# A change to a kernel

A Trainium2 kernel in raw Bass. Each change is traced through the code before it is run; then its result is given, and at the end why.

## The inputs

From the reference program:

~~~python
kernel_name = 'mk_seq_postln_d1_jaxref_r8_41e9c8'
~~~

The reference program's inputs, by name, type and shape:

~~~text
L0_attn_x: float32 [1, 2048, 128]
L0_attn_Wq: float32 [128, 128]
L0_attn_Wk: float32 [128, 128]
L0_attn_Wv: float32 [128, 128]
L0_ffn_wqkv: float32 [2, 128, 1536]
L0_ffn_q_scale: float32 [2, 64]
L0_ffn_k_scale: float32 [2, 64]
L0_ffn_wo: float32 [2, 512, 128]
L0_ffn_ln_g: float32 [2, 128]
L0_ffn_ln_b: float32 [2, 128]
L0_ffn_w1: float32 [2, 128, 682]
L0_ffn_b1: float32 [2, 682]
L0_ffn_w2: float32 [2, 341, 128]
L0_ffn_b2: float32 [2, 128]
~~~

## The kernel

This version passes the check below. Parts that the changes do not touch are left out, as marked.

~~~python
import concourse.bass as bass
from concourse import mybir
from contextlib import ExitStack
import numpy as np
P = 128
N = 2048
TILES = N // P
D = 128
DEPTH = 2
HEADS = 8
DH = 64
PAIRS = HEADS // 2
# ... lines 13 to 16 left out
GROUP = 512
GROUPS = N // GROUP
NEG = -3.0e38
EPS = 1e-5
HALVES = ((0, 64), (64, 128))
def build(nc, x, w_qkv1, rope1, w_qkv, q_scale, k_scale, w_o, ln_g, ln_b, w_1, b_1, w_2, b_2, xpos, out):
# ... lines 23 to 26 left out
    AX = mybir.AxisListType
    ctx = ExitStack()
    with ctx:
        def sb(name, shape, dt=F):
            return ctx.enter_context(nc.sbuf_tensor(name, shape, dt))
        def sem(name):
            return ctx.enter_context(nc.semaphore(name))
        ident = sb("ident", [P, P])
# ... lines 35 to 53 left out
        x_tok = flat[:, 0:N].rearrange("p (t d) -> p t d", d=D)
        w1st = flat[:, N:N + 5 * P].rearrange("p (a e) -> p a e", a=5)
        qk_all = sb("qk_all", [P, TILES, 2 * HEADS, DH])
        arena = qk_all[:].rearrange("p t h d -> p (t h d)")
        rope = arena[:, 0:2 * N].rearrange("p (a n) -> p a n", a=2)
        xt, qt, kt = (arena[:, N * a:N * (a + 1)] for a in (2, 3, 4))
        v1 = arena[:, 5 * N:6 * N].rearrange("p (t d) -> p t d", d=D)
        vx = arena[0:1, 6 * N:7 * N].rearrange("p (t d) -> p t d", d=D)
        rope_tmp = arena[:, 7 * N:7 * N + 2 * GROUP].rearrange("p (a n) -> p a n", a=2)
# ... lines 63 to 67 left out
        bias = sb("bias", [P, 2])
# ... lines 69 to 77 left out
        pbuf = big[:, 0:2 * N].rearrange("p (u n) -> p u n", u=2)
        ptb = big[:, 2 * N:2 * N + 1024].rearrange("p (b n) -> p b n", b=2)
        ptx = big[:, 2 * N + 1024:2 * N + 1152]
        sq = big[:, 0:2048].rearrange("p (u n) -> p u n", u=2)
        qn, ts, tc = (big[:, 1024 * a:1024 * (a + 1)].rearrange("p (h d) -> p h d", d=DH) for a in (0, 1, 2))
        qr, sc, pt2 = (big[:, 1024 * a:1024 * (a + 1)] for a in (2, 3, 4))
# ... lines 84 to 88 left out
        ot = sb("ot", [P, PAIRS, P])
        smax = sb("smax", [P, 8])
        ssum = sb("ssum", [P, 8])
# ... lines 92 to 94 left out
        rs = qk_all[:, 2:4, :, :].rearrange("p t h d -> p (t h d)")
        hn = qk_all[:, 4:6, :, :].rearrange("p t h d -> p (t h d)")
        sqf = qk_all[:, 6:8, :, :].rearrange("p t h d -> p (t h d)")
        ge = qk_all[:, 8:10, :, :].rearrange("p t h d -> p (t h d)")
        gu = qk_all[:, 10:12, :, :].rearrange("p t h d -> p (t h d)")
# ... lines 100 to 114 stand in the diff
        s_hs, s_proj, s_sq, s_qs, s_vsv, s_ks, s_ss = [sem(n) for n in (
            "hs_staged", "qkv_in_psum", "squared", "q_saved", "v_saved", "k_saved", "sumsq_made")]
# ... lines 117 to 124 stand in the diff
        s_vst = [sem("v_staged_0"), sem("v_staged_1")]
        s_cp, s_hc, s_sqf, s_vp2, s_ln, s_rs, s_hr, s_hn = [sem(n) for n in (
            "centred_in_psum", "centred_saved", "centred_squared", "var_in_psum", "var_log", "rstd_row", "hn_scaled", "hn_made")]
        s_g, s_a, s_ge, s_gu, s_y2, s_xf = [sem(n) for n in (
            "gate_in_psum", "value_in_psum", "gelu_made", "gated", "ffn_y", "ffn_out")]
        s_fs, s_ft, s_fo, s_out = sem("final_sum"), sem("final_in_psum"), sem("final_normed"), sem("out_written")
        def after(eng, semaphore, value):
            if not isinstance(value, int) or value > 0:
                eng.wait_ge(semaphore, value)
        def tiles_in_pairs(eng, first, loop_from, loop_to, last, step):
            for t in range(first, loop_from):
                step(t, t % 2)
            with eng.Fori(loop_from // 2, loop_to // 2) as pair:
                for u in range(2):
                    step(2 * pair + u, u)
            for t in range(loop_to, last):
                step(t, t % 2)
        def staged(l, t, u):
            layer = 16 * (3 * TILES // 2 - (1 - u))
# ... lines 144 to 158 stand in the diff
            for s, v in enumerate((q_scale, k_scale)):
                for l in range(DEPTH):
                    sp.dma_start(qkscale[:, l, s, :], v[l:l + 1, :].to_broadcast([P, DH])).then_inc(s_tab, 16)
            for l in range(DEPTH):
                sp.dma_start(wo[:, l], w_o[l].rearrange("(g p) n -> p g n", p=P)).then_inc(s_wrest, 16)
                sp.dma_start(w1[:, l], w_1[l]).then_inc(s_wrest, 16)
                for j, (c, m) in enumerate(CHUNKS):
                    sp.dma_start(w2[0:m, l, j, :], w_2[l, c:c + m, :]).then_inc(s_wrest, 16)
                    for ag in range(2):
                        sp.dma_start(b1[0:m, l, ag, j:j + 1],
# ... lines 169 to 176 stand in the diff
                    sp.dma_start(v_dram[bass.ds(t, 1)].rearrange("o p n -> p (o n)"), v_tmp[:, u, :]).then_inc(s_vout[u], 16)
                tiles_in_pairs(sp, 0, 2, TILES, TILES, write_v)
                for u in range(2):
                    sp.wait_ge(s_vout[u], 8 * TILES * (l + 1))
                def stage(t, u):
                    T = TILES * l + t
                    after(sp, s_pv, T - 1)
                    sp.dma_start(vs[:, u, :], v_dram[bass.ds(t, 1)].rearrange("o p n -> p (o n)")).then_inc(s_vst[u], 16)
                    sp.dma_start(vm[0:64, u, :], v_dram[bass.ds(t, 1), 0:64].rearrange("o p n -> p (o n)")).then_inc(s_vst[u], 16)
                    if not (isinstance(t, int) and t == 0):
                        sp.dma_start(vm[64:128, u, :], v_dram[bass.ds(t - 1, 1), 64:128].rearrange("o p n -> p (o n)")).then_inc(s_vst[u], 16)
                tiles_in_pairs(sp, 0, 2, TILES, TILES, stage)
            for j in range(GROUPS):
                sp.wait_ge(s_fo, 4 * (j + 1))
                sp.dma_start(out.rearrange("b (t p) d -> p (b t) d", p=P)[:, 4 * j:4 * j + 4, :],
                             y_out[:, 4 * j:4 * j + 4, :]).then_inc(s_out, 16)
            sp.wait_ge(s_out, 16 * GROUPS)
        @block.gpsimd
        def _(pool):
            g = nc.gpsimd
            steps = [0]
            def chain(ins):
                steps[0] += 1
                ins.then_inc(s_cchain, 1)
                pool.wait_ge(s_cchain, steps[0])
            chain(g.memset(ident[:], 0.0))
            chain(g.affine_select(out=ident[:], in_=ident[:], compare_op=ALU.not_equal, fill=1.0, base=0,
                                  pattern=[[-1, P]], channel_multiplier=1))
            chain(g.tensor_copy(ident_bf[:], ident[:]))
# ... lines 206 to 209 left out
            chain(g.tensor_scalar(centre[:], ident[:], -1.0 / D, None, ALU.add))
            for m in (mask2, mask2_first):
                chain(g.memset(m[:], 0.0))
                for a, b in HALVES:
# ... lines 214 to 226 left out
            for l in range(DEPTH):
                if l == 0:
                    pool.wait_ge(s_tab, 16 * 8)
                src = xa if l else x0
                if l:
                    pool.wait_ge(s_xf, 2 * GROUPS * l)
                else:
                    pool.wait_ge(s_x0, 2 * GROUPS)
                def stage_h(t, u):
                    T = TILES * l + t
                    after(pool, s_proj, 3 * (T - 1))
# ... lines 238 to 242 left out
                    for h in range(2):
                        o, i = slice(32 * h, 32 * h + 32), slice(32 * (1 - h), 32 * (1 - h) + 32)
# ... lines 245 to 247 left out
                tiles_in_pairs(pool, 0, 2, TILES, TILES, stage_h)
                pool.wait_ge(s_scaled, 3 * TILES * (l + 1))
                def front(t, T):
                    pool.wait_ge(s_qn, T + 1)
                    after(pool, s_tt, 2 * T)
                    g.tensor_tensor(tc.rearrange("p (s h) d -> p s h d", s=2), qn.rearrange("p (s h) d -> p s h d", s=2),
                                    scaled[:, 0, :, bass.ds(t, 1), :].to_broadcast([P, 2, HEADS, DH]),
                                    ALU.mult).then_inc(s_tc, 1)
                def step(t, u):
                    T = TILES * l + t
                    if not (isinstance(t, int) and t + 1 >= TILES):
                        front(t + 1, T + 1)
                    if not (isinstance(t, int) and t < 0):
                        pool.wait_ge(s_inv, T + 1)
                        after(pool, s_pt, 2 * (T - 1))
                        g.tensor_tensor(pr[:, u, :].rearrange("p (b k) -> p b k", b=8), sc.rearrange("p (b k) -> p b k", b=8),
                                        sinv[:, :, None].to_broadcast([P, 8, P]), ALU.mult).then_inc(s_pn, 1)
                tiles_in_pairs(pool, -1, 2, TILES - 2, TILES, step)
        @block.tensor
# ... lines 267 to 298 stand in the diff
                for c in range(0, n, 512):
                    m = min(512, n - c)
                    mm(ps[:, c // 512, 0:m], qt[:, P * i:P * (i + 1)], kt[:, c:c + m], start=True,
                       stop=c // 512 not in masked, skip_group_check=True)
                ins = mm(ps[:, d // 512, d % 512:d % 512 + P], ident_bf[:], mask1[:, 0:P], start=False, stop=True, skip_group_check=True)
# ... lines 304 to 349 stand in the diff
                pe.wait_ge(s_ln1, t + 1)
                ins = tr(ps[:, t // 4, P * (t % 4):P * (t % 4 + 1)], x_tok[:, t, :], ident[:])
                if t % 4 == 3:
                    ins.then_inc(s_x0p, 1)
            for l in range(DEPTH):
                pe.wait_ge(s_wqkv, 16)
                if l == 0:
                    pe.wait_ge(s_x0, 2 * GROUPS)
                def project(t, u):
                    T = TILES * l + t
                    pe.wait_ge(s_hs, T + 1)
                    after(pe, s_vsv, T - 1)
                    after(pe, s_ks, T - 1)
                    for a in range(3):
                        mm(ps[:, 3 * u + a, :], hs[:, u, :], wqkv[:, l, INNER * a:INNER * (a + 1)], start=True, stop=True).then_inc(s_proj, 1)
                tiles_in_pairs(pe, 0, 2, TILES, TILES, project)
# ... lines 366 to 372 stand in the diff
                        for g in range(PAIRS):
# ... lines 374 to 380 stand in the diff
                           start=True, stop=False, skip_group_check=True)
                    pe.wait_ge(s_kev, T + 1)
                    pe.wait_ge(s_qev, T + 1)
                    even = kring[:, :, 0:4:3, :] if u == 0 else kring[:, :, 1:3, :]
                    odd = kring[:, :, u:u + 3:2, :]
                    for g in range(PAIRS):
                        for w, keys in enumerate((even, odd)):
                            c = 256 * (g % 2) + P * w
                            ins = mm(ps[:, 2 + g // 2, c:c + P], qbd[:, g, w].rearrange("p h q -> p (h q)"), keys[:, g],
                                     start=False, stop=True, skip_group_check=True)
                    ins.then_inc(s_s, 1)
                def outputs(t, T, u):
                    pe.wait_ge(s_pn, T + 1)
                    after(pe, s_xb, 2 * T)
                    for b in range(2):
                        for a in range(4):
                            c = 512 * b + P * a
                            ins = tr(ps[:, 4 + b, P * a:P * (a + 1)], pr[:, u, c:c + P], ident[:])
                        ins.then_inc(s_pt, 1)
                    pe.wait_ge(s_vst[u], staged(l, t, u))
                    after(pe, s_oe, 2 * T)
                    for b in range(2):
                        pe.wait_ge(s_pte, 2 * T + b + 1)
                        for a in range(4):
                            g, w = 2 * b + a // 2, a % 2
                            c = 512 * b + P * a
# ... lines 407 to 423 stand in the diff
                        pe.wait_ge(s_xb, 2 * (TILES * l + 4 * j + 4))
                        if j >= 2:
                            pe.wait_ge(s_sqf, J - 1)
                            pe.wait_ge(s_hc, J - 1)
                        mm(ps[:, j % 2, :], centre[:], xb[:, GROUP * j:GROUP * (j + 1)], start=True, stop=True).then_inc(s_cp, 1)
                    if j:
                        J = GROUPS * l + j - 1
                        pe.wait_ge(s_sqf, J + 1)
                        mm(ps[:, 2 + j - 1, :], average[:], sqf[:, GROUP * (j - 1):GROUP * j], start=True, stop=True).then_inc(s_vp2, 1)
                pe.wait_ge(s_ln, l + 1)
                for j in range(GROUPS):
                    J = GROUPS * l + j
                    pe.wait_ge(s_hn, J + 1)
                    for c, (o, m) in enumerate(CHUNKS):
                        after(pe, s_gu, 3 * (J - 1) + c + 1)
                        mm(ps[0:m, 2 * c, :], w1[:, l, HID + o:HID + o + m], hn[:, GROUP * j:GROUP * (j + 1)],
                           start=True, stop=True).then_inc(s_g, 1)
                        mm(ps[0:m, 2 * c + 1, :], w1[:, l, o:o + m], hn[:, GROUP * j:GROUP * (j + 1)],
                           start=True, stop=True).then_inc(s_a, 1)
                    after(pe, s_xf, 2 * J)
                    for c, (o, m) in enumerate(CHUNKS):
                        pe.wait_ge(s_gu, 3 * J + c + 1)
                        ins = mm(ps[:, 6, :], w2[0:m, l, c, :], gu[0:m, GROUP * c:GROUP * (c + 1)],
                                 start=c == 0, stop=c == len(CHUNKS) - 1)
                    ins.then_inc(s_y2, 1)
            for t in range(TILES):
                pe.wait_ge(s_fs, 2 * (t // 4 + 1))
                ins = tr(ps[:, t // 4, P * (t % 4):P * (t % 4 + 1)], fin[:, P * t:P * (t + 1)], ident[:])
                if t % 4 == 3:
                    ins.then_inc(s_ft, 1)
        @block.scalar
        def _(act):
            act_fn = nc.scalar.activation
# ... lines 457 to 480 stand in the diff
                        act.wait_ge(s_t1, ends1[i - 2])
# ... lines 482 to 489 stand in the diff
                act.wait_ge(s_x0p, j + 1)
                act_fn(x0[0:64, GROUP * j:GROUP * (j + 1)], ps[0:64, j, :], ACT.Copy).then_inc(s_x0, 1)
            for l in range(DEPTH):
                def project(t, u):
                    T = TILES * l + t
                    qk = qk_all[:, bass.ds(t, 1), :, :].rearrange("p o h d -> p (o h d)")
                    act.wait_ge(s_proj, 3 * T + 1)
                    after(act, s_ss, T - 1)
                    act_fn(sq[:, u, 0:INNER], ps[:, 3 * u, :], ACT.Square).then_inc(s_sq, 1)
                    act_fn(qk[:, 0:INNER], ps[:, 3 * u, :], ACT.Copy).then_inc(s_qs, 1)
                    act.wait_ge(s_proj, 3 * T + 3)
                    after(act, s_vout[u], 8 * (T - u))
                    act_fn(v_tmp[:, u, :], ps[:, 3 * u + 2, :],
                           ACT.Copy).then_inc(s_vsv, 1)
                    act.wait_ge(s_ks, T + 1)
                    act_fn(sq[:, u, INNER:2 * INNER], qk[:, INNER:2 * INNER], ACT.Square).then_inc(s_sq, 1)
                tiles_in_pairs(act, 0, 2, TILES, TILES, project)
                act.wait_ge(s_nm, l + 1)
                act_fn(ssm[:], ssm[:], ACT.Sqrt).then_inc(s_nq, 1)
                def transposed(t, T, u):
                    act.wait_ge(s_tt, 2 * T + 1)
                    act_fn(kring[:, :, u:u + 3:2, :], ps[:, 0, :].rearrange("p (g a k) -> p g a k", g=PAIRS, a=2),
                           ACT.Copy).then_inc(s_kev, 1)
                    act.wait_ge(s_tt, 2 * T + 2)
                    for h, (a, b) in enumerate(HALVES):
                        ins = act_fn(qbd[a:b, :, :, h, :], ps[a:b, 1, :].rearrange("p (g w q) -> p g w q", g=PAIRS, w=2), ACT.Copy)
# ... lines 516 to 540 stand in the diff
                    J = GROUPS * l + j
                    act.wait_ge(s_cp, J + 1)
                    act_fn(hc[:, GROUP * j:GROUP * (j + 1)], ps[:, j % 2, :], ACT.Copy).then_inc(s_hc, 1)
                    act_fn(sqf[:, GROUP * j:GROUP * (j + 1)], ps[:, j % 2, :], ACT.Square).then_inc(s_sqf, 1)
                act.wait_ge(s_vp2, GROUPS * (l + 1))
                act_fn(rs, ps[:, 2:6, :].rearrange("p b n -> p (b n)"), ACT.Ln, bias=eps[:, 0:1]).then_inc(s_ln, 1)
                act.wait_ge(s_ln, l + 1)
                act_fn(rs, rs, ACT.Exp, scale=-0.5).then_inc(s_rs, 1)
                for j in range(GROUPS):
                    J = GROUPS * l + j
                    for c, (o, m) in enumerate(CHUNKS):
                        act.wait_ge(s_g, 3 * J + c + 1)
                        after(act, s_gu, 3 * (J - 1) + c + 1)
                        act_fn(ge[0:m, GROUP * c:GROUP * (c + 1)], ps[0:m, 2 * c, :], ACT.Gelu,
                               bias=b1[0:m, l, 1, c:c + 1]).then_inc(s_ge, 1)
            act.wait_ge(s_ve, 2)
            act_fn(std[:], std[:], ACT.Sqrt).then_inc(s_sd, 1)
        @block.vector
# ... lines 559 to 573 stand in the diff
                    v.tensor_tensor(dst[:, part], rope_tmp[:, 0, :], rope_tmp[:, 1, :], ALU.add).then_inc(s_qkt, 1)
            def maximum1(i):
                dve.wait_ge(s_s1, i + 1)
                after(dve, s_e1, i - 1)
                v.tensor_reduce(nmax[:, i % 2:i % 2 + 1], ps[:, 0:4, :].rearrange("p b n -> p (b n)")[:, 0:keys1(i)],
                                AX.X, ALU.max, negate=True).then_inc(s_m1, 1)
                dve.wait_ge(s_m1, i + 1)
                v.tensor_scalar(bias[:, i % 2:i % 2 + 1], nmax[:, i % 2:i % 2 + 1], SCALE1, None, ALU.mult).then_inc(s_b1, 1)
            def residual1(i):
                v.reciprocal(rinv[:, i % 2:i % 2 + 1], rsum[:, i % 2:i % 2 + 1]).then_inc(s_ri1, 1)
                dve.wait_ge(s_ri1, i + 1)
                dve.wait_ge(s_pv1, ends1[i])
                v.scalar_tensor_tensor(x_tok[:, i, :], ps[:, 6 + i % 2, 0:P], rinv[:, i % 2:i % 2 + 1], x_tok[:, i, :],
                                       ALU.mult, ALU.add).then_inc(s_o1, 1)
                dve.wait_ge(s_o1, i + 1)
                v.bn_stats(stats[:, i, :], x_tok[:, i, :]).then_inc(s_bs, 1)
                dve.wait_ge(s_bs, i + 1)
                v.bn_aggr(mean_var[:, i, :], stats[:, i, :]).then_inc(s_ba, 1)
            def inverse_std(n):
                dve.wait_ge(s_ba, TILES * n)
                v.tensor_scalar(std[:], mean_var[:, :, 1], EPS, None, ALU.add).then_inc(s_ve, 1)
# ... lines 595 to 604 stand in the diff
            for t in range(TILES):
                v.tensor_scalar(x_tok[:, t, :], x_tok[:, t, :], mean_var[:, t, 0:1], rstd[:, t:t + 1],
                                ALU.subtract, ALU.mult).then_inc(s_ln1, 1)
            for j in range(GROUPS):
                dve.wait_ge(s_x0p, j + 1)
                v.tensor_copy(x0[64:128, GROUP * j + 1:GROUP * (j + 1) + 1], ps[64:128, j, :]).then_inc(s_x0, 1)
            for l in range(DEPTH):
                src = xa if l else x0
                def project(t, u):
# ... lines 614 to 618 left out
                    v.tensor_reduce(ss[:, bass.ds(t, 1), :].rearrange("p o h -> p (o h)"), sq[:, u, :].rearrange("p (h d) -> p h d", d=DH),
                                    AX.X, ALU.add).then_inc(s_ss, 1)
                tiles_in_pairs(dve, 0, 2, TILES, TILES, project)
# ... lines 622 to 629 left out
                def front(t, T):
                    after(dve, s_tc, T)
                    after(dve, s_ts, 2 * T)
                    v.tensor_tensor(qn, qk_all[:, bass.ds(t, 1), :, :].rearrange("p o h d -> p (o h) d"),
                                    rn[:, bass.ds(t, 1), :].rearrange("p o h -> p (o h)")[:, :, None].to_broadcast([P, 2 * HEADS, DH]),
                                    ALU.mult).then_inc(s_qn, 1)
                    dve.wait_ge(s_qn, T + 1)
                    after(dve, s_qr, T)
                    qh, th = (z.rearrange("p (s h) d -> p s h d", s=2) for z in (qn, ts))
                    for h in range(2):
                        o, i = slice(32 * h, 32 * h + 32), slice(32 * (1 - h), 32 * (1 - h) + 32)
                        v.tensor_tensor(th[:, :, :, o], qh[:, :, :, i],
                                        scaled[:, 1, :, bass.ds(t, 1), o].to_broadcast([P, 2, HEADS, 32]),
                                        ALU.mult).then_inc(s_ts, 1)
                def rotate(t, T):
# ... lines 645 to 665 stand in the diff
                        c = bass.ds(P * t + h, P)
# ... lines 667 to 685 stand in the diff
                    J = GROUPS * l + j
                    part = slice(GROUP * j, GROUP * (j + 1))
                    dve.wait_ge(s_hc, J + 1)
                    v.tensor_tensor(hn[:, part], hc[:, part], rs[:, part], ALU.mult).then_inc(s_hr, 1)
                    dve.wait_ge(s_hr, J + 1)
                    v.tensor_scalar(hn[:, part], hn[:, part], cols[:, l, 0:1], cols[:, l, 1:2], ALU.mult, ALU.add).then_inc(s_hn, 1)
                for j in range(GROUPS):
                    J = GROUPS * l + j
                    for c, (o, m) in enumerate(CHUNKS):
                        dve.wait_ge(s_a, 3 * J + c + 1)
                        dve.wait_ge(s_ge, 3 * J + c + 1)
                        after(dve, s_y2, J)
                        v.scalar_tensor_tensor(gu[0:m, GROUP * c:GROUP * (c + 1)], ps[0:m, 2 * c + 1, :], b1[0:m, l, 0, c:c + 1],
                                               ge[0:m, GROUP * c:GROUP * (c + 1)], ALU.add, ALU.mult).then_inc(s_gu, 1)
                    dve.wait_ge(s_y2, J + 1)
                    for h, (a, b) in enumerate(HALVES):
                        part = slice(GROUP * j + h, GROUP * (j + 1) + h)
                        v.scalar_tensor_tensor(xa[a:b, part], ps[a:b, 6, :], cols[a:b, l, 2:3], xb[a:b, part],
                                               ALU.add, ALU.add).then_inc(s_xf, 1)
                    if l == DEPTH - 1:
                        dve.wait_ge(s_xf, 2 * J + 2)
                        for h, (a, b) in enumerate(HALVES):
                            part = slice(GROUP * j + h, GROUP * (j + 1) + h)
                            v.tensor_tensor(fin[a:b, GROUP * j:GROUP * (j + 1)], xa[a:b, part], x0[a:b, part],
                                            ALU.add).then_inc(s_fs, 1)
# ... lines 711 to 717 left out
            for t in range(TILES):
                v.tensor_scalar(y_out[:, t, :], tile(t), mean_var[:, t, 0:1], rstd[:, t:t + 1],
                                ALU.subtract, ALU.mult).then_inc(s_fo, 1)
def rope_constants():
    i = np.arange(D // 2, dtype=np.float32)
    theta = np.power(np.float32(10000.0), (np.float32(-2.0) * i / np.float32(D)).astype(np.float32)).astype(np.float32)
    angle = np.arange(N, dtype=np.float32)[:, None] * theta[None, :]
    cos, sin = np.cos(angle).astype(np.float32), np.sin(angle).astype(np.float32)
    sign = np.where(np.arange(D) % 2 == 0, -1.0, 1.0).astype(np.float32)
    return np.ascontiguousarray(np.stack([np.repeat(cos, 2, 1).T, (np.repeat(sin, 2, 1) * sign).T]))
def xpos_constants():
    f = np.float32
    half = np.arange(0, DH, 2, dtype=f)
    inv = (f(1.0) / np.power(f(10000.0), half / f(DH))).astype(f)
    t = np.arange(N, dtype=f)
# ... lines 733 to 735 left out
    scale = np.power(base[None, :], power[:, None]).astype(f)
    both = lambda a: np.concatenate([a, a], -1).astype(f)
    cos, sin, scale = both(np.cos(freqs)), both(np.sin(freqs)), both(scale)
    sign = np.where(np.arange(DH) < DH // 2, -1.0, 1.0).astype(f)
    return np.ascontiguousarray(np.stack([cos * scale * f(8), sin * scale * sign * f(8), cos / scale, sin / scale * sign]))
def kernel(L0_attn_x, L0_attn_Wq, L0_attn_Wk, L0_attn_Wv, L0_ffn_wqkv, L0_ffn_q_scale, L0_ffn_k_scale, L0_ffn_wo,
# ... lines 742 to 756 left out
    for name, a in arrays.items():
        a = np.ascontiguousarray(np.asarray(a))
        feeds[f"in_{name}"] = a
        args.append(nc.dram_tensor(f"in_{name}", a.shape, mybir.dt.from_np(a.dtype), kind="ExternalInput").ap())
# ... lines 761 to 764 left out
~~~

## The check

Each version is built for the chip and then run in the instruction-level simulator with its race detector on. The run must end, and the outputs must be finite and agree with the reference within bounds. A version can fail by a data race, a semaphore race, a deadlock, NaN or inf, wrong values, a read of memory that it has not written, or a refusal by the build. The simulator fills memory that was never written with NaN and refuses most reads of bytes that still belong to an earlier tile.

## Change 1, to the kernel above

~~~diff
--- before.py
+++ after.py
@@ -100,15 +100,16 @@
         fin = qk_all[:, 12:14, :, :].rearrange("p t h d -> p (t h d)")
         y_out = qk_all[:, 14:16, :, :].rearrange("p t h d -> p (t h d)").rearrange("p (t d) -> p t d", d=D)
         ps = ctx.enter_context(nc.psum_tensor("ps", [P, 8, 512], F))
-        s_x, s_w1st, s_rope, s_wqkv, s_wrest, s_tab = [sem(n) for n in (
-            "x_loaded", "w1st_loaded", "rope_loaded", "wqkv_loaded", "wrest_loaded", "tables_loaded")]
+        s_x, s_rope = [[sem(f"{n}_loaded_{j}") for j in range(GROUPS)] for n in ("x", "rope")]
+        s_w1st, s_wqkv, s_wrest, s_tab = [sem(n) for n in ("w1st_loaded", "wqkv_loaded", "wrest_loaded", "tables_loaded")]
         s_const, s_cchain, s_scaled = sem("constants_made"), sem("constants_step"), sem("tables_scaled")
         s_xtp, s_xt = sem("xt_in_psum"), sem("xt_saved")
         s_qkp, s_rc, s_rsn, s_qkt = sem("qk_in_psum"), sem("rope_cos"), sem("rope_sin"), sem("qk_roped")
         s_vp, s_v = sem("v1_in_psum"), sem("v1_saved")
-        s_vx = sem("v1_rows_moved")
+        s_vx = [sem(f"v1_rows_moved_{j}") for j in range(GROUPS)]
         s_s1, s_m1, s_b1, s_e1 = sem("scores1"), sem("max1"), sem("bias1"), sem("exp1")
-        s_t1, s_te1, s_pv1, s_ri1, s_o1 = sem("p1_transposed"), sem("pt1_saved"), sem("out1"), sem("rinv1"), sem("res1")
+        s_t1, s_pv1, s_ri1, s_o1 = sem("p1_transposed"), sem("out1"), sem("rinv1"), sem("res1")
+        s_te1 = {"scalar": sem("pt1_saved_by_scalar"), "vector": sem("pt1_saved_by_vector")}
         s_bs, s_ba, s_sd, s_rd, s_ln1 = sem("bn_stats"), sem("bn_aggr"), sem("std_made"), sem("rstd_made"), sem("normed")
         s_ve, s_eps = sem("var_eps"), sem("eps_made")
         s_x0p, s_x0, s_xac = sem("x0_in_psum"), sem("x0_saved"), sem("xa_copied")
@@ -117,8 +118,8 @@
         s_nm, s_nq, s_nr = sem("norm_clipped"), sem("norm_rooted"), sem("norm_inverted")
         s_qn, s_tc, s_ts, s_qr = sem("qk_normed"), sem("times_cos"), sem("times_sin"), sem("qk_rotated")
         s_tt, s_kev, s_qev = sem("qk_transposed"), sem("kt_saved"), sem("qt_saved")
-        s_s, s_mx, s_sub, s_exp, s_sum, s_inv, s_pn = [sem(n) for n in (
-            "scores", "score_max", "score_shifted", "score_exp", "exp_sum", "exp_inv", "probs")]
+        s_s, s_mx, s_exp, s_inv, s_pn = [sem(n) for n in (
+            "scores", "score_max", "score_exp", "exp_inv", "probs")]
         s_pt, s_pte, s_pv, s_oe, s_y, s_xb = [sem(n) for n in (
             "probs_transposed", "pt_saved", "pv_in_psum", "ot_saved", "attn_y", "xb_made")]
         s_vout = [sem("v_written_0"), sem("v_written_1")]
@@ -144,15 +145,44 @@
             return layer * l + 24 * (t - u) + (48 if u else 32)
         def keys1(i):
             return min(P * (i + 1) + 1, N)
-        ends1 = list(np.cumsum([len(range(0, i + 1, 4)) + (keys1(i) > P * (i + 1)) for i in range(TILES)]).tolist())
+        LOTS = []
+        ends1 = []
+        by = {"scalar": 0, "vector": 0}
+        for i in range(TILES):
+            lots = [list(range(k, min(k + 4, i + 1))) for k in range(0, i + 1, 4)]
+            lots += [None] * (keys1(i) > P * (i + 1))
+            for n, keys in enumerate(lots):
+                who = "scalar" if n < 2 else "vector"
+                by[who] += 1
+                LOTS.append((i, keys, who, by[who]))
+            ends1.append(len(LOTS))
+        def lots_of(i):
+            return range(ends1[i - 1] if i else 0, ends1[i])
+        def await_saved1(eng, lot):
+            if lot >= 0:
+                _, _, who, count = LOTS[lot]
+                eng.wait_ge(s_te1[who], count)
+        def save1(eng, copy, lot):
+            _, keys, who, _ = LOTS[lot]
+            eng.wait_ge(s_t1, lot + 1)
+            after(eng, s_pv1, lot - 1)
+            if keys is None:
+                ins = copy(ptx[0:1, :], ps[0:1, 4 + lot % 2, 0:P])
+            else:
+                m = P * len(keys)
+                ins = copy(ptb[:, lot % 2, 0:m], ps[:, 4 + lot % 2, 0:m])
+            ins.then_inc(s_te1[who], 1)
         SCALE1 = 1.0 / float(np.sqrt(np.float32(D)))
         block = ctx.enter_context(nc.Block())
         @block.sync
         def _(sp):
-            sp.dma_start(x_tok[:], x.rearrange("b (t p) d -> p (b t) d", p=P)).then_inc(s_x, 16)
-            sp.dma_start(w1st[:], w_qkv1.rearrange("a p e -> p a e")).then_inc(s_w1st, 16)
-            for c in range(2):
-                sp.dma_start(rope[:, c, :], rope1[c]).then_inc(s_rope, 16)
+            for j in range(GROUPS):
+                sp.dma_start(x_tok[:, 4 * j:4 * j + 4, :], x.rearrange("b (t p) d -> p (b t) d", p=P)[:, 4 * j:4 * j + 4, :]).then_inc(s_x[j], 16)
+                if j == 0:
+                    sp.dma_start(w1st[:], w_qkv1.rearrange("a p e -> p a e")).then_inc(s_w1st, 16)
+            for j in range(GROUPS):
+                part = slice(GROUP * j, GROUP * (j + 1))
+                sp.dma_start(rope[:, :, part], rope1.rearrange("a p n -> p a n")[:, :, part]).then_inc(s_rope[j], 16)
             sp.dma_start(wqkv[:], w_qkv.rearrange("l p n -> p l n")).then_inc(s_wqkv, 16)
             for s in range(4):
                 sp.dma_start(table[:, s, :, :], xpos[s].rearrange("(t p) d -> p t d", p=P)).then_inc(s_tab, 16)
@@ -169,8 +199,9 @@
                                      b_1[l, ag * HID + c:ag * HID + c + m].rearrange("(p o) -> p o", o=1)).then_inc(s_wrest, 16)
                 for j, v in enumerate((ln_g, ln_b, b_2)):
                     sp.dma_start(cols[:, l, j:j + 1], v[l].rearrange("(p o) -> p o", o=1)).then_inc(s_wrest, 16)
-            sp.wait_ge(s_v, 4)
-            sp.dma_start(vx[0:1, :, :], v1[0:1, :, :]).then_inc(s_vx, 16)
+            for j in range(GROUPS):
+                sp.wait_ge(s_v, j + 1)
+                sp.dma_start(vx[0:1, 4 * j:4 * j + 4, :], v1[0:1, 4 * j:4 * j + 4, :]).then_inc(s_vx[j], 16)
             for l in range(DEPTH):
                 def write_v(t, u):
                     sp.wait_ge(s_vsv, TILES * l + t + 1)
@@ -267,32 +298,34 @@
         def _(pe):
             mm, tr = nc.tensor.matmul, nc.tensor.transpose
             pe.wait_ge(s_const, 1)
-            pe.wait_ge(s_x, 16)
             for t in range(TILES):
+                pe.wait_ge(s_x[t // 4], 16)
                 ins = tr(ps[:, t // 4, P * (t % 4):P * (t % 4 + 1)], x_tok[:, t, :], ident[:])
                 if t % 4 == 3:
                     ins.then_inc(s_xtp, 1)
             pe.wait_ge(s_w1st, 16)
-            for j in range(GROUPS):
+            def project1(j):
                 pe.wait_ge(s_xt, j + 1)
+                after(pe, s_v, j)
+                if j >= 2:
+                    i = 4 * (j - 1)
+                    for lot in lots_of(i - 2):
+                        await_saved1(pe, lot)
+                    pe.wait_ge(s_o1, i - 1)
                 for s in range(2):
-                    n = 2 * j + s
-                    after(pe, s_rsn, n - 1)
+                    after(pe, s_rsn, 2 * j + s - 1)
                     for r in range(2):
-                        ins = mm(ps[:, 4 + 2 * (n % 2) + r, :], w1st[:, 2 * s + r, :], xt[:, GROUP * j:GROUP * (j + 1)],
+                        ins = mm(ps[:, 4 + 2 * s + r, :], w1st[:, 2 * s + r, :], xt[:, GROUP * j:GROUP * (j + 1)],
                                  start=True, stop=True)
                     ins.then_inc(s_qkp, 1)
-            for t in range(TILES):
-                ins = mm(ps[:, t // 4, P * (t % 4):P * (t % 4 + 1)], xt[:, P * t:P * (t + 1)], w1st[:, 4, :], start=True, stop=True)
-                if t % 4 == 3:
-                    ins.then_inc(s_vp, 1)
-            lots = 0
+                pe.wait_ge(s_rsn, 2 * j + 1)
+                for a in range(4):
+                    t = 4 * j + a
+                    ins = mm(ps[:, 4, P * a:P * (a + 1)], xt[:, P * t:P * (t + 1)], w1st[:, 4, :], start=True, stop=True)
+                ins.then_inc(s_vp, 1)
             def scores1(i):
-                if i == 0:
-                    pe.wait_ge(s_v, 4)
-                    pe.wait_ge(s_qkt, 2 * GROUPS)
-                else:
-                    pe.wait_ge(s_e1, i)
+                pe.wait_ge(s_qkt, 2 * min(GROUPS, (i + 1) // 4 + 1))
+                after(pe, s_e1, i)
                 n = keys1(i)
                 d, e = P * i, min(P * (i + 1), n)
                 masked = (d // 512, (n - 1) // 512)
@@ -304,46 +337,50 @@
                 if n > e:
                     ins = mm(ps[:, e // 512, e % 512:e % 512 + 1], ident_bf[:], mask1[:, P:P + 1], start=False, stop=True, skip_group_check=True)
                 ins.then_inc(s_s1, 1)
+            def transpose1(lot):
+                i, keys, _, _ = LOTS[lot]
+                await_saved1(pe, lot - 2)
+                bank = 4 + lot % 2
+                if keys is None:
+                    ins = tr(ps[0:1, bank, 0:P], pbuf[:, i % 2, P * (i + 1):P * (i + 1) + 1], ident[:])
+                else:
+                    for a, k in enumerate(keys):
+                        ins = tr(ps[:, bank, P * a:P * (a + 1)], pbuf[:, i % 2, P * k:P * (k + 1)], ident[:])
+                ins.then_inc(s_t1, 1)
+            def product1(lot):
+                i, keys, _, _ = LOTS[lot]
+                await_saved1(pe, lot)
+                if keys is None:
+                    pe.wait_ge(s_vx[(i + 1) // 4], 16)
+                    ins = mm(ps[:, 6 + i % 2, 0:P], ptx[0:1, :], vx[0:1, i + 1, :], start=False, stop=True)
+                else:
+                    for a, k in enumerate(keys):
+                        ins = mm(ps[:, 6 + i % 2, 0:P], ptb[:, lot % 2, P * a:P * (a + 1)], v1[:, k, :],
+                                 start=k == 0, stop=lot == ends1[i] - 1 and a == len(keys) - 1)
+                ins.then_inc(s_pv1, 1)
             def output1(i):
-                nonlocal lots
                 pe.wait_ge(s_e1, i + 1)
-                first = True
-                groups = [list(range(k, min(k + 4, i + 1))) for k in range(0, i + 1, 4)]
-                extra = keys1(i) > P * (i + 1)
-                if extra:
-                    groups.append(None)
-                def transpose(group):
-                    nonlocal lots
-                    after(pe, s_te1, lots - 1)
-                    bank = 4 + lots % 2
-                    if group is None:
-                        ins = tr(ps[0:1, bank, 0:P], pbuf[:, i % 2, P * (i + 1):P * (i + 1) + 1], ident[:])
-                    else:
-                        for a, k in enumerate(group):
-                            ins = tr(ps[:, bank, P * a:P * (a + 1)], pbuf[:, i % 2, P * k:P * (k + 1)], ident[:])
-                    ins.then_inc(s_t1, 1)
-                    lots += 1
-                    return lots - 1
-                def product(group, lot, start, stop):
-                    pe.wait_ge(s_te1, lot + 1)
-                    if group is None:
-                        pe.wait_ge(s_vx, 16)
-                        ins = mm(ps[:, 6 + i % 2, 0:P], ptx[0:1, :], vx[0:1, i + 1, :], start=False, stop=True)
-                    else:
-                        for a, k in enumerate(group):
-                            ins = mm(ps[:, 6 + i % 2, 0:P], ptb[:, lot % 2, P * a:P * (a + 1)], v1[:, k, :],
-                                     start=start and a == 0, stop=stop and a == len(group) - 1)
-                    return ins
+                pe.wait_ge(s_v, i // 4 + 1)
+                if i % 4 == 3 and i < TILES - 1:
+                    pe.wait_ge(s_rsn, 2 * min(GROUPS, (i + 9) // 4))
+                    pe.wait_ge(s_v, min(GROUPS, (i + 9) // 4))
+                if i == 0:
+                    pe.wait_ge(s_rsn, 4)
+                    pe.wait_ge(s_v, 2)
                 after(pe, s_o1, i - 1)
-                lot = transpose(groups[0])
-                for n, group in enumerate(groups):
-                    after_this = transpose(groups[n + 1]) if n + 1 < len(groups) else None
-                    ins = product(group, lot, n == 0, n == len(groups) - 1)
-                    ins.then_inc(s_pv1, 1)
-                    lot = after_this
+                lots = list(lots_of(i))
+                transpose1(lots[0])
+                for lot in lots:
+                    if lot != lots[-1]:
+                        transpose1(lot + 1)
+                    product1(lot)
+            for j in range(2):
+                project1(j)
             for i in range(TILES + 1):
                 if i < TILES:
                     scores1(i)
+                if i and i % 4 == 0 and i // 4 + 1 < GROUPS:
+                    project1(i // 4 + 1)
                 if i:
                     output1(i - 1)
             for t in range(TILES):
@@ -366,7 +403,7 @@
                 pe.wait_ge(s_vsv, TILES * (l + 1))
                 pe.wait_ge(s_ks, TILES * (l + 1))
                 pe.wait_ge(s_wrest, 16 * 28)
-                def scores(t, T, u):
+                def transposes(t, T, u):
                     pe.wait_ge(s_qr, T + 1)
                     after(pe, s_qev, T)
                     for s, bank in ((1, 0), (0, 1)):
@@ -374,7 +411,8 @@
                             c = INNER * s + P * g
                             ins = tr(ps[:, bank, P * g:P * (g + 1)], qr[:, c:c + P], ident[:])
                         ins.then_inc(s_tt, 1)
-                    after(pe, s_sub, T)
+                def scores(t, T, u):
+                    after(pe, s_exp, 8 * T)
                     first = isinstance(t, int) and t == 0
                     for b in range(2):
                         mm(ps[:, 2 + b, :], ident_bf[:], (mask2_first if first else mask2)[:].rearrange("p g w a k -> p (g w a k)"),
@@ -407,17 +445,23 @@
                             ins = mm(ps[:, 6 + b, P * a:P * (a + 1)], (vs if w else vm)[:, u, P * g:P * (g + 1)], pt2[:, c:c + P],
                                      start=True, stop=True)
                     ins.then_inc(s_pv, 1)
+                def project_out(t, T):
                     pe.wait_ge(s_oe, 2 * T + 2)
                     for g in range(PAIRS):
                         ins = mm(ps[:, 4, 0:P], wo[:, l, g, :], ot[:, g, :], start=g == 0, stop=g == PAIRS - 1)
                     ins.then_inc(s_y, 1)
                 def step(t, u):
                     T = TILES * l + t
-                    if not (isinstance(t, int) and t >= TILES):
+                    exact = isinstance(t, int)
+                    if not (exact and t >= TILES):
+                        transposes(t, T, u)
+                    if not (exact and t < 2):
+                        project_out(t - 2, T - 2)
+                    if not (exact and t >= TILES):
                         scores(t, T, u)
-                    if not (isinstance(t, int) and t < 1):
+                    if not (exact and not 1 <= t <= TILES):
                         outputs(t - 1, T - 1, 1 - u)
-                tiles_in_pairs(pe, 0, 2, TILES, TILES + 1, step)
+                tiles_in_pairs(pe, 0, 2, TILES, TILES + 2, step)
                 for j in range(GROUPS + 1):
                     if j < GROUPS:
                         J = GROUPS * l + j
@@ -457,24 +501,17 @@
             for j in range(GROUPS):
                 act.wait_ge(s_xtp, j + 1)
                 act_fn(xt[:, GROUP * j:GROUP * (j + 1)], ps[:, j, :], ACT.Copy).then_inc(s_xt, 1)
-            for j in range(GROUPS):
+            def save_v1(j):
                 act.wait_ge(s_vp, j + 1)
-                act_fn(v1[:, 4 * j:4 * j + 4, :].rearrange("p t d -> p (t d)"), ps[:, j, :], ACT.Copy).then_inc(s_v, 1)
-            lots = 0
-            def save1(i):
-                nonlocal lots
-                groups = [min(4, i + 1 - k) for k in range(0, i + 1, 4)]
-                if keys1(i) > P * (i + 1):
-                    groups.append(0)
-                for m in groups:
-                    act.wait_ge(s_t1, lots + 1)
-                    after(act, s_pv1, lots - 1)
-                    if m:
-                        act_fn(ptb[:, lots % 2, 0:P * m], ps[:, 4 + lots % 2, 0:P * m], ACT.Copy).then_inc(s_te1, 1)
-                    else:
-                        act_fn(ptx[0:1, :], ps[0:1, 4 + lots % 2, 0:P], ACT.Copy).then_inc(s_te1, 1)
-                    lots += 1
+                act_fn(v1[:, 4 * j:4 * j + 4, :].rearrange("p t d -> p (t d)"), ps[:, 4, :], ACT.Copy).then_inc(s_v, 1)
+            for j in range(2):
+                save_v1(j)
             for i in range(TILES + 1):
+                if i and i % 4 == 0 and i // 4 + 1 < GROUPS:
+                    save_v1(i // 4 + 1)
+                if i:
+                    for lot in lots_of(i - 1)[:2]:
+                        save1(act, lambda o, x: act_fn(o, x, ACT.Copy), lot)
                 if i < TILES:
                     act.wait_ge(s_b1, i + 1)
                     if i >= 2:
@@ -482,8 +519,6 @@
                         act.wait_ge(s_ri1, i - 1)
                     act_fn(pbuf[:, i % 2, 0:keys1(i)], ps[:, 0:4, :].rearrange("p b n -> p (b n)")[:, 0:keys1(i)], ACT.Exp,
                            bias=bias[:, i % 2:i % 2 + 1], scale=SCALE1, accum_out=rsum[:, i % 2:i % 2 + 1]).then_inc(s_e1, 1)
-                if i:
-                    save1(i - 1)
             act.wait_ge(s_ve, 1)
             act_fn(std[:], std[:], ACT.Sqrt).then_inc(s_sd, 1)
             for j in range(GROUPS):
@@ -516,25 +551,25 @@
                         if h:
                             ins.then_inc(s_qev, 1)
                 def exponentials(t, T, u):
-                    act.wait_ge(s_sub, T + 1)
-                    act_fn(sc, sc, ACT.Exp).then_inc(s_exp, 1)
-                def outputs(t, T, u):
+                    act.wait_ge(s_mx, T + 1)
+                    after(act, s_pn, T)
+                    after(act, s_inv, T)
+                    for c in range(8):
+                        act_fn(sc[:, P * c:P * (c + 1)], ps[:, 2 + c // 4, P * (c % 4):P * (c % 4 + 1)], ACT.Exp,
+                               bias=smax[:, c:c + 1], accum_out=ssum[:, c:c + 1]).then_inc(s_exp, 1)
+                def save_pt(t, T, u):
                     after(act, s_pv, T)
                     for b in range(2):
                         act.wait_ge(s_pt, 2 * T + b + 1)
                         act_fn(pt2[:, 512 * b:512 * (b + 1)], ps[:, 4 + b, :], ACT.Copy).then_inc(s_pte, 1)
-                    act.wait_ge(s_pv, T + 1)
-                    after(act, s_y, T)
-                    for h, (a, b) in enumerate(HALVES):
-                        o = ps[a:b, 6:8, :].rearrange("p b (g w h q) -> p (b g w) h q", g=2, w=2, h=2)
-                        act_fn(ot[a:b].rearrange("p g (w q) -> p (g w) q", w=2), o[:, :, h, :], ACT.Copy).then_inc(s_oe, 1)
                 def step(t, u):
                     T = TILES * l + t
-                    if not (isinstance(t, int) and t >= TILES):
+                    exact = isinstance(t, int)
+                    if not (exact and t >= TILES):
                         transposed(t, T, u)
-                    if not (isinstance(t, int) and t < 1):
-                        outputs(t - 1, T - 1, 1 - u)
-                    if not (isinstance(t, int) and t >= TILES):
+                    if not (exact and t < 1):
+                        save_pt(t - 1, T - 1, 1 - u)
+                    if not (exact and t >= TILES):
                         exponentials(t, T, u)
                 tiles_in_pairs(act, 0, 2, TILES, TILES + 1, step)
                 for j in range(GROUPS):
@@ -559,15 +594,15 @@
         def _(dve):
             v = nc.vector
             v.memset(eps[:], EPS).then_inc(s_eps, 1)
-            dve.wait_ge(s_rope, 32)
-            for j in range(GROUPS):
+            def rope1_chunk(j):
                 part = slice(GROUP * j, GROUP * (j + 1))
+                dve.wait_ge(s_rope[j], 16)
                 for s, dst in enumerate((qt, kt)):
                     n = 2 * j + s
                     dve.wait_ge(s_qkp, n + 1)
                     after(dve, s_qkt, n)
                     for r in range(2):
-                        v.tensor_tensor(rope_tmp[:, r, :], ps[:, 4 + 2 * (n % 2) + r, :], rope[:, r, part],
+                        v.tensor_tensor(rope_tmp[:, r, :], ps[:, 4 + 2 * s + r, :], rope[:, r, part],
                                         ALU.mult).then_inc(s_rsn if r else s_rc, 1)
                     dve.wait_ge(s_rc, n + 1)
                     dve.wait_ge(s_rsn, n + 1)
@@ -595,10 +630,16 @@
                 dve.wait_ge(s_sd, n)
                 v.reciprocal(rstd[:], std[:]).then_inc(s_rd, 1)
                 dve.wait_ge(s_rd, n)
+            for j in range(2):
+                rope1_chunk(j)
             for i in range(TILES + 1):
                 if i < TILES:
                     maximum1(i)
+                if i and i % 4 == 0 and i // 4 + 1 < GROUPS:
+                    rope1_chunk(i // 4 + 1)
                 if i:
+                    for lot in lots_of(i - 1)[2:]:
+                        save1(dve, v.tensor_copy, lot)
                     dve.wait_ge(s_e1, i)
                     residual1(i - 1)
             inverse_std(1)
@@ -645,21 +686,20 @@
                     dve.wait_ge(s_ts, 2 * T + 2)
                     dve.wait_ge(s_tc, T + 1)
                     v.tensor_tensor(qr, tc.rearrange("p h d -> p (h d)"), ts.rearrange("p h d -> p (h d)"), ALU.add).then_inc(s_qr, 1)
-                def shift_scores(t, T, u):
+                def maximum(t, T, u):
                     s3 = ps[:, 2:4, :].rearrange("p b (c k) -> p (b c) k", c=4)
                     dve.wait_ge(s_s, T + 1)
-                    after(dve, s_sub, T)
-                    v.tensor_reduce(smax[:], s3, AX.X, ALU.max).then_inc(s_mx, 1)
-                    dve.wait_ge(s_mx, T + 1)
+                    v.tensor_reduce(smax[:], s3, AX.X, ALU.max, negate=True).then_inc(s_mx, 1)
+                def invert_sums(t, T, u):
+                    dve.wait_ge(s_exp, 8 * T + 8)
                     after(dve, s_pn, T)
-                    v.tensor_tensor(sc.rearrange("p (c k) -> p c k", c=8), s3, smax[:, :, None].to_broadcast([P, 8, P]),
-                                    ALU.subtract).then_inc(s_sub, 1)
-                def sums(t, T, u):
-                    dve.wait_ge(s_exp, T + 1)
-                    after(dve, s_inv, T)
-                    v.tensor_reduce(ssum[:], sc.rearrange("p (c k) -> p c k", c=8), AX.X, ALU.add).then_inc(s_sum, 1)
-                    dve.wait_ge(s_sum, T + 1)
                     v.reciprocal(sinv[:], ssum[:]).then_inc(s_inv, 1)
+                def save_out(t, T, u):
+                    dve.wait_ge(s_pv, T + 1)
+                    after(dve, s_y, T)
+                    for h, (a, b) in enumerate(HALVES):
+                        o = ps[a:b, 6:8, :].rearrange("p b (g w h q) -> p (b g w) h q", g=2, w=2, h=2)
+                        v.tensor_copy(ot[a:b].rearrange("p g (w q) -> p (g w) q", w=2), o[:, :, h, :]).then_inc(s_oe, 1)
                 def residual(t, T):
                     dve.wait_ge(s_y, T + 1)
                     for h, (a, b) in enumerate(HALVES):
@@ -667,19 +707,22 @@
                         v.tensor_tensor(xb[a:b, c], ps[a:b, 4, 0:P], src[a:b, c], ALU.add).then_inc(s_xb, 1)
                 def step(t, u):
                     T = TILES * l + t
-                    ahead = not (isinstance(t, int) and t + 1 >= TILES)
-                    now = not (isinstance(t, int) and not 0 <= t < TILES)
+                    exact = isinstance(t, int)
+                    ahead = not (exact and t + 1 >= TILES)
+                    now = not (exact and not 0 <= t < TILES)
+                    if not (exact and t < 2):
+                        residual(t - 2, T - 2)
                     if ahead:
                         front(t + 1, T + 1)
                     if now:
-                        shift_scores(t, T, u)
+                        maximum(t, T, u)
                     if ahead:
                         rotate(t + 1, T + 1)
+                    if not (exact and not 1 <= t <= TILES):
+                        save_out(t - 1, T - 1, 1 - u)
                     if now:
-                        sums(t, T, u)
-                    if not (isinstance(t, int) and t < 1):
-                        residual(t - 1, T - 1)
-                tiles_in_pairs(dve, -1, 2, TILES - 2, TILES + 1, step)
+                        invert_sums(t, T, u)
+                tiles_in_pairs(dve, -1, 2, TILES - 2, TILES + 2, step)
                 dve.wait_ge(s_rs, l + 1)
                 dve.wait_ge(s_wrest, 16 * 28)
                 for j in range(GROUPS):
~~~

### Trace

1. Diff, in order.
- Semaphores: `s_x`, `s_rope`, `s_vx` become lists per group; `s_te1` becomes one per saving engine; `s_sub`, `s_sum` go.
- A table `LOTS` names, for each transposed lot, its keys, saver and count; helpers `await_saved1`, `save1`.
- SP loads x, rope and vx in four pieces.
- PE phase 1: `project1(j)` uses banks 4 to 7, with v1 in bank 4, and is interleaved with the score loop.
- PE layers: `transposes`, `project_out(t-2)`, `scores(t)`, `outputs(t-1)`, with range up to TILES+2.
- ACT: `save_v1`, two lots per row, then exp; layer exps read PSUM with bias `smax` and accumulate into `ssum`; the `ot` save leaves.
- DVE: `rope1_chunk` interleaved, later lots saved, `maximum` negated, `invert_sums`, `save_out`, residual two behind.

2. LOTS. Row 0: `[0]` and None, both scalar, lots 0 and 1. Row 4: `[0..3]`, `[4]`, None; the third goes to vector. Row 15: four lots, no None, since `keys1(15)` is 2048. Counts in `by` run per engine, and each semaphore has one incrementing engine, so a wait for `count` can be met only by the named lot or a later one of that engine. No mixed increments.

3. Start of phase 1. PE transposes x into banks 0 to 3 after `s_x[t // 4]`. `project1(0)` writes 4,5 then 6,7, waits `s_rsn` 1, then writes v1 in bank 4. Can DVE still be reading bank 4? Reads of banks 4 and 5 by n=0 end at the r=1 increment, and the Trainium skill's PSUM page calls the VectorE queue strict FIFO, so both are past. `project1(1)` waits `s_v` 1 (ACT has read bank 4), `s_rsn` 1 and 2 for the two pairs. Banks are free in turn.

4. Scores. `2 * min(GROUPS, (i + 1) // 4 + 1)`: row 3 reads keys 0 to 512, hence two groups, waits 4. Row 7 needs group 2, waits 6; row 11 needs 8; row 15 is capped at 8. Group 2 is projected in loop trip 4, group 3 in trip 8, ahead of need. Do scores overwrite unsaved xt banks? Row 7 first reaches bank 2, after `project1(2)` waited `s_xt` 3; bank 3 is first reached at row 11, after `s_xt` 4.

5. Trip i=4. PE: scores1(4), project1(2), output1(3). Banks 4 and 5 were last used by output1(2), whose products awaited every save. Banks 6 and 7 need residuals 1 and 2: `pe.wait_ge(s_o1, i - 1)` is 3, exactly residual 2. After it, output1(3) waits `s_rsn` 6 and `s_v` 3, since (3+9)//4 is 3. For i=7 the result is 4: 8 and 4. For i=11 the cap gives 8 and 4, already met. Output1(0) has its own 4 and 2. The lots cannot land on unread projections.

6. Is trip 4 a cycle? DVE: residual(2) at trip 3 lets project1(2) go; then maximum1(4) needs only scores1(4), issued before the projection; then rope(2) feeds `s_rsn` 5, which releases v1. ACT: save_v1(2), lots of row 3, exp(4). Scores1(4) needs `s_e1` 4, from exp(3) in ACT's trip 3. Every edge points backward. Trip 8 has the same shape, plus DVE's one lot of row 7, saved after rope(3), as PE issues it after project1(3).

7. `ptb`, `ptx` between two writers. save1 waits `s_pv1` lot-1, so product lot-2 has read that slot, and it had itself awaited the other writer. Rows have at least two lots, so the previous ptx is at most lot-2. PE's PSUM overwrite is guarded by `await_saved1(pe, lot - 2)`. ACT and DVE saving neighbouring lots are in banks 4 and 5, distinct. DVE copying PSUM to SBUF is a legal access.

8. v1 and vx. Output1(3) reads vx row 4 under `s_vx[1]`; output1(7) under `s_vx[2]`, saved at trip 4. Output1(i) waits `s_v` i//4+1. pbuf: exp(i) still waits `ends1[i-2]`, and `s_ri1` guards rsum. Longer-lived xt and w1st: xt lies in `arena`, whose later writers come after `s_x0`; what else aliases `flat` is in left-out lines.

9. Layer, PE. Step t: transposes into banks 0,1 after qev T; kev precedes qev on ACT's FIFO. project_out(t-2) writes bank 4: outputs(t-2) waited both `s_pte`, so its transposes are saved. outputs(t-1) waits `s_xb` 2(T-1), which is residual T-2: bank 4 is read. t=0,1: no project_out; t=1 runs outputs(0). Loop trip t=2: project_out(0), outputs(1). t=16: project_out(14), outputs(15); t=17: project_out(15) only. All sixteen are covered.

10. Banks 2,3 and smax. Scores(t) waits `s_exp` 8T, all eight exps of t-1. DVE's maximum(t) waits s_s T+1; ACT waits s_mx T+1, so their reads of one bank are ordered. Could maximum(t+1) overwrite `smax` under an exp? It follows s_s T+2, issued by PE after s_exp 8T+8; closed. `sc` waits `s_pn` T, `ssum` waits `s_inv` T, sinv waits s_pn T. The negated max added as bias is the former subtraction; column c matches `ps[:, 2 + c // 4, ...]` in both. Each exp writes its own ssum column, completed before invert by 8T+8.

11. kring and qbd: transposed(t+1) waits s_tt of t+1, which PE issues after scores(t); the tensor page gives matmuls start and completion in program order. `ot`: save_out(t-1) waits s_y T-1, which is project_out(t-2); PE's next PV waits `s_oe` 2T.

12. Layer deadlock, middle step t. DVE residual(t-2) needs project_out(t-2), needing save_out(t-2) from DVE step t-1 and transposes(t) from rotate(t) in step t-1. maximum(t) needs scores(t): ACT transposed(t) and exp(t-1), earlier. rotate(t+1) needs Pool front(t+1), needing transposes(t). save_out(t-1) needs outputs(t-1): s_pn T from invert(t-1), residual(t-2) already issued, save_pt(t-1), ahead of exp(t) on ACT. invert(t) needs exp(t), needing only maximum(t), pr(t-1), invert(t-1). No edge comes back. DVE t=-1 gives front(0) and rotate(0); t=17 gives residual(15).

13. Layer tail. LN writes bank 4 at j=3, after `s_xb` 2*(16l+16); banks 2,3 follow exps already past. Bank 5 was saved under s_pte. Names `s_sub`, `s_sum` appear in no printed line remaining.

14. Nothing found. The riskiest access is project_out in bank 4, shared with probability transposes and DVE's residual; `after(pe, s_xb, 2 * T)` and the s_pte waits close it. Left-out aliases leave a small doubt. The forecast is a pass.

Verdict before the run: it passes the check (chance of passing: 87 in 100).

### Result

The version passed the check.

## Why change 1 passed

A near version failed with a data race:

~~~text
PsumBankConflict: PSUM bank conflict (core 0): Activation READ(ps) and the earlier PE WRITE(ps) both use PSUM bank 4, partitions 0-31, and nothing orders them: the earlier instruction is PE instruction #79 and engine Activation is only synchronized with PE instructions through #75.
Prior Instruction I-906 :  PE Matmult out=[dt.float32@ps_set+2432:[[4096, 128], [1, 128]]] in=[dt.float32@ident_set:[[128, 128], [1, 128]], dt.float32@big_set+2432:[[7168, 128], [1, 128]]] start_tensor_calc=True stop_tensor_calc=True is_transpose=True tile_size=(128, 128) tile_position=(0, 0)  update:S[p1_transposed]++1
[cut]
~~~

From that version to this one:

~~~diff
--- before.py
+++ after.py
@@ -325,5 +325,5 @@
                 ins.then_inc(s_vp, 1)
             def scores1(i):
-                pe.wait_ge(s_qkt, 4 if i < 3 else 2 * min(GROUPS, (i + 1) // 4 + 1))
+                pe.wait_ge(s_qkt, 2 * min(GROUPS, (i + 1) // 4 + 1))
                 after(pe, s_e1, i)
                 n = keys1(i)
@@ -363,6 +363,6 @@
                 pe.wait_ge(s_v, i // 4 + 1)
                 if i % 4 == 3 and i < TILES - 1:
-                    pe.wait_ge(s_rsn, 2 * min(GROUPS, (i + 5) // 4))
-                    pe.wait_ge(s_v, min(GROUPS, (i + 5) // 4))
+                    pe.wait_ge(s_rsn, 2 * min(GROUPS, (i + 9) // 4))
+                    pe.wait_ge(s_v, min(GROUPS, (i + 9) // 4))
                 if i == 0:
                     pe.wait_ge(s_rsn, 4)
~~~

The easiest place to break is phase 1 at loop trip 4. PE issues `project1(2)`, which puts v1 group 2 in bank 4, and then `output1(3)`, whose first lot is lot 6, also bank 4. ACT's `save_v1(2)` reads bank 4 between them. Lot 6 must therefore wait for `s_v` 3, and `2 * min(GROUPS, (i + 9) // 4)` with its `s_v` partner gives `s_rsn` 6 and `s_v` 3 at i=3, and 8 and 4 at i=7.

The near version used `(i + 5) // 4`: only 4 and 2 at i=3, and 6 and 3 at i=7, one group short. The other differing line only lowers the score wait of rows 0 to 2 from 4 to 2 and does not touch this pair. Its message names I-906, a transpose with `p1_transposed`. Output offset 2432 is 4*512+384, bank 4 column 384; input offset 2432 is 2048+384, `pbuf` half 1, key block 3. That fits row 3, lot 6, and counting the PE instructions in the printed code agrees: #75 is the last v1 matmul of `project1(2)` and #79 is the last transpose of lot 6. The message does not print the Activation read, but `save_v1(2)` is the read of bank 4 that waits for `s_vp` 3, which #75 sets.

The rule is in the message (an unordered pair on one bank) and in the Trainium skill's PSUM page, which says different engines on the same bank and quadrant collide. The `s_rsn` part likewise protects bank 7, still read by the rope of group 2, from row 3's products; the near version lacked that wait too, but the message shown does not report that race.

On a chip. No chip run of this version is shown, and a pass in the simulator leaves that open.

The trace in hindsight. The forecast was right. Step 5 decided it: it computed (3+9)//4 = 3, hence `s_rsn` 6 and `s_v` 3, and 8 and 4 for i=7, which is exactly what the near version lacked. Step 14 named `project_out` in bank 4 of the layers as the riskiest access; the near run broke in phase 1's bank 4 instead, a place step 5 had already closed. Steps 8 and 14 left the aliases of `flat` open on left-out lines; the pass settles that doubt for the simulator only.

To carry over. When a PSUM bank is reused between interleaved phases, recompute at each crossing trip which group last used the bank, and check that the wait counts that group's readers on every engine, not the group before.
